# A change to a kernel

A Trainium2 kernel in Tile. Each change is traced through the code before it is run; then its result is given, and at the end why.

## The kernel

This version passes the check below. Parts that the changes do not touch are left out, as marked.

~~~python
from contextlib import ExitStack
from types import SimpleNamespace
import concourse.bass as bass
import concourse.tile as tile
from concourse import mybir
from concourse.masks import make_identity
from concourse._compat import with_exitstack
F32 = mybir.dt.float32
F32R = mybir.dt.float32r
I32 = mybir.dt.int32
AF = mybir.ActivationFunctionType
ALU = mybir.AluOpType
AX = mybir.AxisListType
PSUM = bass.MemoryType.PSUM
P = 128
D = 256
H = 16
HD = 16
HT = 8
G = 4
TG = G * P
# ... lines 22 to 24 left out
FP4_MAGIC = 2.0**22 - 64.0
FP4_LEAST = 1.25 * FP4_MAGIC
# ... lines 27 to 29 left out
def macaron_kernel(
# ... lines 31 to 46 left out
    gate: bass.AP,
    memories: bass.AP,
    memory_norms: bass.AP,
    w1_t: bass.AP,
    b1: bass.AP,
    w2_t: bass.AP,
    b2: bass.AP,
    out: bass.AP,
):
    nc = tc.nc
    NB, S, _ = x.shape
    NG = NB * S // TG
    GB = S // TG
    CB = S // P
    NI = w_gate.shape[0]
    NM = memories.shape[0]
    FF = w1_t.shape[1]
    NF = FF // P
    NV = HD + 1
    DCH = [(0, 128), (128, 128), (256, 128), (384, 128), (512, 96), (608, 96)]
    NHALF = NI // 2
    WP = 88
    x_v = x.rearrange("b s d -> (b s) d").rearrange("(g t p) d -> g p t d", t=G, p=P)
    out_v = out.rearrange("b s d -> (b s) d").rearrange("(g t p) d -> g p t d", t=G, p=P)
    const = ctx.enter_context(tc.tile_pool(name="const", bufs=1))
    xpool = ctx.enter_context(tc.tile_pool(name="xpool", bufs=1))
    xn_pool = ctx.enter_context(tc.tile_pool(name="xn_pool", bufs=1))
    ln_pool = ctx.enter_context(tc.tile_pool(name="ln_pool", bufs=2))
# ... lines 75 to 80 stand in the diff
    wu_n = raw.tile([WP, NI // WP, D], F32, name="wu_n")
    wg_v = w_gate.rearrange("(c p) k -> p c k", p=WP)
    wu_v = w_up.rearrange("(c p) k -> p c k", p=WP)
    for q in range(2):
        part = slice(4 * q, 4 * q + 4)
        nc.sync.dma_start(out=wg_n[:, part, :], in_=wg_v[:, part, :])
        nc.scalar.dma_start(out=wu_n[:, part, :], in_=wu_v[:, part, :])
    X = []
    for g in range(NG):
        xg = xpool.tile([P, G, D], F32, name=f"x_{g}")
        X.append(xg)
        if g == 0:
            nc.gpsimd.dma_start(out=xg, in_=x_v[g])
    wd_n = raw.tile([P, 2, NI], F32, name="wd_n")
    nc.scalar.dma_start(out=wd_n, in_=w_down.rearrange("(c p) k -> p c k", p=P))
    for g in range(1, NG):
        nc.sync.dma_start(out=X[g], in_=x_v[g])
    w1 = w_l1.tile([P, 2, FF], F32R, name="w1")
    w2 = w_l1.tile([P, NF, D], F32R, name="w2")
    b1c = w_l1.tile([P, NF], F32, name="b1c")
    nc.sync.dma_start(out=b1c, in_=b1.rearrange("(f p) -> p f", p=P))
    b2_r = w_l1.tile([P, D], F32R, name="b2_r")
    wq = w_l1.tile([P, 2, D], F32, name="wq")
    nc.sync.dma_start(out=wq, in_=wq_t.rearrange("(k p) n -> p k n", p=P))
    wkv = w_l1.tile([P, 2, 2 * D], F32, name="wkv")
    nc.sync.dma_start(out=wkv[:, :, 0:D], in_=wk_t.rearrange("(k p) n -> p k n", p=P))
# ... lines 107 to 114 stand in the diff
        nc.sync.dma_start(
            out=mem_d[:, :, m, :],
            in_=memories[m].rearrange("h d e -> (h d) e").rearrange("(c p) e -> p c e", p=P),
        )
        nc.sync.dma_start(
            out=nrm_d[:, :, m],
            in_=memory_norms[m].rearrange("h d -> (h d)").rearrange("(c p) -> p c", p=P),
        )
    ident = const.tile([P, P], F32, name="ident")
    make_identity(nc, ident)
    ones = const.tile([P, P], F32, name="ones")
    nc.gpsimd.memset(ones, 1.0)
    ones_r = const.tile([P, P], F32R, name="ones_r")
    nc.vector.tensor_copy(ones_r, ones)
    tri = const.tile([P, P], F32, name="tri")
    nc.gpsimd.affine_select(
        out=tri, in_=ones, pattern=[[1, P]], compare_op=ALU.is_ge, fill=0.0, base=0,
        channel_multiplier=-1,
    )
    blk8 = const.tile([P, HT], F32, name="blk8")
    nc.gpsimd.affine_select(
        out=blk8, in_=ones[:, 0:HT], pattern=[[-HD, HT]], compare_op=ALU.is_ge, fill=0.0, base=0,
        channel_multiplier=1,
    )
    nc.gpsimd.affine_select(
        out=blk8, in_=blk8, pattern=[[HD, HT]], compare_op=ALU.is_ge, fill=0.0, base=HD - 1,
        channel_multiplier=-1,
# ... lines 142 to 146 left out
    def order_keeper():
        last = {}
        def pin(ins):
            e = ins.ins.engine
            if e in last:
                tc.add_manual_dep(
                    ins.ins, last[e].name,
                    mybir.DependencyInfo(
                        mybir.DependencyClass.NoSync, mybir.DependencyReason.DATA
                    ),
                    reason="order",
                )
            if not loose:
                last[e] = ins.ins
            return ins
        def behind():
            st = ExitStack()
            for ins in last.values():
                st.enter_context(tc.issue_after(ins))
            return st
        return pin, behind
    loose = []
    pin, behind = order_keeper()
    def tile_stats(xt, mv):
        st = ln_pool.tile([P, 6], F32, tag="ln_s1", name="ln_s1")
        pin(nc.vector.bn_stats(out=st, in_=xt))
        pin(nc.vector.bn_aggr(out=mv, in_=st))
# ... lines 174 to 190 left out
    def statistics(sizes, dues):
        mv = ln_pool.tile([P, NG * G, 2], F32, tag="ln_mv", name="ln_mv")
        lr = ln_pool.tile([P, NG * G], F32, tag="ln_r", name="ln_r")
        lb = ln_pool.tile([P, NG * G], F32, tag="ln_b", name="ln_b")
        def work(g0, size):
            out = []
            for n in range(G * g0, G * (g0 + size)):
                out.append(lambda n=n: tile_stats(X[n // G][:, n % G, :], mv[:, n, :]))
            n = slice(G * g0, G * (g0 + size))
            terms = []
            def term(k):
                if not terms:
                    terms.extend(norm_terms(mv[:, n, :], lr[:, n], lb[:, n]))
                terms[k]()
            return out + [lambda k=k: term(k) for k in range(5)]
        first, plan = [], {}
        begun = g0 = 0
        for size in sizes:
# ... lines 209 to 212 left out
            if due <= begun:
                first += shares
            n, span = len(shares), due - begun
            for u in range(begun, due):
                plan[u] = shares[(u - begun) * n // span : (u + 1 - begun) * n // span]
            begun, g0 = due, g0 + size
# ... lines 219 to 231 stand in the diff
    NT = NG * G
    PLANS = {
        "start": ((1, 1, 2, 4, 4, 4), [max(0, G * (g - 1)) for g in range(NG)]),
        "fp4": ((2, 4, 4, 4, 2), [max(0, G * (g - 1)) for g in range(NG)]),
        "decay": ((2, 2, 4, 4, 4), [max(0, G * g - 5) for g in range(NG)]),
        "ternary": ((2, 2, 4, 4, 4), [max(0, g - 1) for g in range(NG)]),
# ... lines 238 to 242 left out
    def begin(kind, left):
        if kind not in begun:
            ln = statistics(*PLANS[kind])
            begun[kind] = [ln, list(ln.first)]
        ln, shares = begun[kind]
        for _ in range(-(-len(shares) // left)):
            shares.pop(0)()
        if left == 1:
            xn = xn_pool.tile([P, G, D], F32, tag="xn", name="xn")
            ln.normalize(xn, 0)
            begun[kind] = (ln, xn)
    def bias_rows(b, rows, pool):
        hi = pool.tile([P, D], F32R, tag="b_hi", name="b_hi")
        nc.vector.tensor_copy(hi, b)
        lo = pool.tile([P, D], F32, tag="b_lo", name="b_lo")
        nc.vector.tensor_tensor(lo, b, hi.bitcast(F32), ALU.subtract)
        top = pool.tile([P, D], F32, tag="b_top", name="b_top")
        nc.vector.tensor_scalar(top, hi.bitcast(F32), ident[:, 0:1], None, ALU.mult)
        nc.vector.scalar_tensor_tensor(rows, lo, ident[:, 1:2], top, ALU.mult, ALU.add)
    def fp4_scale(v, pool, mul, pin):
        vb = v.rearrange("p (b k) -> p b k", k=16)
        np_, nb, _ = vb.shape
        am = pool.tile([P, nb], F32, tag="q_am", name="q_am")[:np_]
        pin(nc.vector.tensor_reduce(am, vb, AX.X, ALU.max, apply_absolute_value=True))
        sc = pool.tile([P, nb], F32, tag="q_sc", name="q_sc")[:np_]
        pin(nc.vector.tensor_scalar(sc, am, -1.0 / 6.0, -1e-12, ALU.mult, ALU.min))
        rs = pool.tile([P, nb], F32, tag="q_rs", name="q_rs")[:np_]
        pin(nc.vector.tensor_scalar(rs, sc, -FP4_TIE, None, ALU.mult))
        pin(nc.vector.reciprocal(rs, rs))
        pin(mul.tensor_tensor(vb, vb, rs[:, :, None].to_broadcast([np_, nb, 16]), ALU.mult))
        return sc
    def fp4_round(v, sc, pool, mul, pin):
        vb = v.rearrange("p (b k) -> p b k", k=16)
        np_, nb, _ = vb.shape
        mg = pool.tile([P, nb * 16], F32, tag="q_mg", name="q_mg")[:np_]
        nc.scalar.activation(mg, v, AF.Abs, scale=FP4_MAGIC)
        pin(nc.vector.scalar_tensor_tensor(v, mg, FP4_LEAST, v, ALU.max, ALU.add))
        pin(nc.vector.scalar_tensor_tensor(v, mg, FP4_LEAST, v, ALU.max, ALU.subtract))
        pin(mul.tensor_tensor(vb, vb, sc[:, :, None].to_broadcast([np_, nb, 16]), ALU.mult))
    def transpose_group(src, dst, psum, tag, both_act=False, pin=lambda ins: ins):
        for k in range(2):
            pt = psum.tile([P, TG], F32, tag=tag, name="pt")
            for j in range(G):
                pin(
                    nc.tensor.transpose(
                        pt[:, j * P : (j + 1) * P], src[:, j, k * P : (k + 1) * P], ident
                    )
                )
            if k == 0 or both_act:
                nc.scalar.copy(dst[:, k, :], pt)
            else:
                pin(nc.vector.tensor_copy(dst[:, k, :], pt))
    def fp4_first(xn, mg, pool):
        v = xn.rearrange("p t d -> p (t d)")
        vb = v.rearrange("p (b k) -> p b k", k=16)
        nb = G * D // 16
        wide = [P, nb, 16]
        am = pool.tile([P, nb], F32, tag="q0_am", name="q_am")
        pin(nc.vector.tensor_reduce(am, vb, AX.X, ALU.max, apply_absolute_value=True))
        sc = pool.tile([P, nb], F32, tag="q0_sc", name="q_sc")
        pin(nc.vector.tensor_scalar(sc, am, -1.0 / 6.0, -1e-12, ALU.mult, ALU.min))
        rs = pool.tile([P, nb], F32, tag="q0_rs", name="q_rs")
        pin(nc.vector.tensor_scalar(rs, sc, -FP4_TIE, None, ALU.mult))
        pin(nc.vector.reciprocal(rs, rs))
        nc.gpsimd.tensor_tensor(vb, vb, rs[:, :, None].to_broadcast(wide), ALU.mult)
        nc.scalar.activation(mg, v, AF.Abs, scale=FP4_MAGIC)
        def round_it():
            for op in (ALU.add, ALU.subtract):
                pin(nc.vector.scalar_tensor_tensor(v, mg, FP4_LEAST, v, ALU.max, op))
            nc.gpsimd.tensor_tensor(vb, vb, sc[:, :, None].to_broadcast(wide), ALU.mult)
        return round_it
    wg = w_f0.tile([P, 2, NI], F32, name="wg")
    wu = w_f0.tile([P, 2, NI], F32, name="wu")
    wd = w_f0.tile([P, len(DCH), D], F32, name="wd")
    with (
        tc.tile_pool(name="prep_ps", bufs=2, space=PSUM, side="right") as prep_ps,
        tc.tile_pool(name="prep_pq", bufs=1, space=PSUM, side="right") as prep_pq,
# ... lines 320 to 325 stand in the diff
            wide = [np_, nb, 16]
            am = qp0[:np_, bank, at : at + nb]
            sp = qp0[:np_, bank, at + nb : at + 2 * nb]
            pin(nc.vector.tensor_reduce(am, vb, AX.X, ALU.max, apply_absolute_value=True))
            pin(nc.vector.tensor_scalar(sp, am, -1.0 / 6.0, -1e-12, ALU.mult, ALU.min))
            rs = prep_q.tile([P, nb], F32, tag="q_rs", name="q_rs")[:np_]
            pin(nc.vector.tensor_scalar(rs, sp, -FP4_TIE, None, ALU.mult))
            pin(nc.vector.reciprocal(rs, rs))
# ... lines 334 to 341 stand in the diff
                pin(nc.gpsimd.tensor_tensor(vb, vb, sc[:, :, None].to_broadcast(wide), ALU.mult))
            return round_part
        def half(src, q):
            return src[:, 4 * q : 4 * q + 4, :].rearrange("p c k -> p (c k)")
        def weights_turn(src, dst, q):
            for k in range(2):
                pt = prep_ps.tile([P, 4, WP], F32, tag="pt", name="pt")
                for c in range(4):
                    nc.tensor.transpose(
                        pt[:, c, :], src[:, 4 * q + c, k * P : (k + 1) * P], ident[:WP, :WP]
                    )
                nc.scalar.copy(
                    dst[:, k, q * NHALF : (q + 1) * NHALF], pt.rearrange("p c n -> p (c n)")
                )
        ln = statistics(*PLANS["start"])
        n_0 = G + 5
        round_g, round_u = scale_part(half(wg_n, 0), 0, 0), scale_part(half(wu_n, 0), 1, 0)
        for share in ln.first[:n_0]:
            share()
# ... lines 361 to 381 stand in the diff
            for c in range(2):
                nc.tensor.transpose(
# ... lines 384 to 442 stand in the diff
    def prep_ternary(w, raw_w, prep, ps, tag):
# ... lines 444 to 467 stand in the diff
    gneg = w_l1.tile([P, H], F32, name="gneg")
    gsr = w_l1.tile([P, 4, 2, 2], F32, name="gsr")
    def prep_memory(prep):
        b2_n = prep.tile([P, D], F32, tag="b_n", name="b2_n")
        nc.sync.dma_start(out=b2_n, in_=b2.partition_broadcast(P))
        bias_rows(b2_n, b2_r, prep)
# ... lines 474 to 478 left out
        nc.gpsimd.memset(nrmb, 0.0)
        nc.gpsimd.memset(dblk, 0.0)
        for c in range(2):
            nc.gpsimd.tensor_copy(dblk[:, c, c * HT : (c + 1) * HT], blk8)
            for m in range(NM):
                nc.gpsimd.tensor_scalar(
# ... lines 485 to 491 stand in the diff
            gsig.rearrange("p (c r e) -> p c r e", c=2, e=2),
        )
    def ffn_fp4(prepare, after):
        with ExitStack() as st:
            lnp = st.enter_context(tc.tile_pool(name="f0_ln", bufs=2))
            hp = st.enter_context(tc.tile_pool(name="f0_h", bufs=3))
            ps_t = st.enter_context(tc.tile_pool(name="f0_pt", bufs=2, space=PSUM))
            ps_h = st.enter_context(tc.tile_pool(name="f0_ph", bufs=2, space=PSUM))
            ps_o = st.enter_context(tc.tile_pool(name="f0_po", bufs=1, space=PSUM))
            ps_q = st.enter_context(tc.tile_pool(name="f0_pq", bufs=1, space=PSUM))
            xts, hs, hts = {}, {}, {}
            raw_w_stack, raw_w = ExitStack(), {}
            ln, xts[0] = begun.pop("fp4")
# ... lines 505 to 520 stand in the diff
                am, sp = qp[:, at : at + nb], qp[:, at + nb : at + 2 * nb]
                pin(nc.vector.tensor_reduce(am, vb, AX.X, ALU.max, apply_absolute_value=True))
                pin(nc.vector.tensor_scalar(sp, am, -1.0 / 6.0, -1e-12, ALU.mult, ALU.min))
                rs = pool.tile([P, nb], F32, tag="q_rs", name="q_rs")
# ... lines 525 to 598 stand in the diff
                ht = hts.pop(i)
                po = ps_o.tile([P, D], F32, tag="po", name="po")
                for c, (_, kn) in enumerate(DCH):
                    pin(
                        nc.tensor.matmul(
                            po,
                            lhsT=ht[:kn, c, :],
                            rhs=wd[:kn, c, :],
                            start=(c == 0),
                            stop=(c == len(DCH) - 1),
                        )
                    )
                pin(
                    nc.vector.scalar_tensor_tensor(
# ... lines 613 to 670 stand in the diff
            hp = st.enter_context(tc.tile_pool(name="f1_h", bufs=2))
            tp = st.enter_context(tc.tile_pool(name="f1_t", bufs=4))
            ps_t = st.enter_context(tc.tile_pool(name="f1_pt", bufs=2, space=PSUM))
            ps_h = st.enter_context(tc.tile_pool(name="f1_ph", bufs=4, space=PSUM))
            ps_o = st.enter_context(tc.tile_pool(name="f1_po", bufs=2, space=PSUM))
            xns, xts, hs = {}, {}, {}
            ln, xns[0] = begun.pop("ternary")
            loose.append("ternary")
            def norm(g):
                xn = xn_pool.tile([P, G, D], F32, tag="xn", name="xn")
                for j in range(G):
                    n = G * g + j
                    pin(
                        nc.vector.tensor_scalar(
                            xn[:, j, :], X[g][:, j, :], ln.mv[:, n, 0:1], ln.lr[:, n : n + 1],
                            ALU.subtract, ALU.mult,
                        )
                    )
                xns[g] = xn
            def norm_turn(g):
                xn = xns.pop(g)
                xh = lnp.tile([P, 2, TG], F32R, tag="xh", name="xh")
                xl = lnp.tile([P, 2, TG], F32R, tag="xl", name="xl")
                for k in range(2):
                    pt = ps_t.tile([P, TG], F32, tag="pt", name="pt")
                    for j in range(G):
                        nc.tensor.transpose(
                            pt[:, j * P : (j + 1) * P], xn[:, j, k * P : (k + 1) * P], ident
                        )
                    nc.scalar.copy(xh[:, k, :], pt)
                    pin(
                        nc.vector.tensor_tensor(
                            xl[:, k, :], pt, xh[:, k, :].bitcast(F32), ALU.subtract
                        )
                    )
                xts[g] = (xh, xl)
            def hidden(g, between):
# ... lines 708 to 732 left out
            def down(g):
                hh, hl = hs.pop(g)
                for j in range(G):
                    po = ps_o.tile([P, D], F32, tag="po", name="po")
# ... lines 737 to 772 left out
    def score_products(pin, kt, qz, sc, r):
        rows = slice(32 * r, 32 * r + 32)
# ... lines 775 to 781 left out
        at = ap.tile([P, 4, P], F32, tag="at", name="at")
# ... lines 783 to 807 left out
    def state_update(pin, pst, before, sp):
        after = sp.tile([P, 2, 2, HD], F32, tag="state", name="state")
# ... lines 810 to 824 left out
    def recalled(pin, qs, before, py):
        for m in range(2):
            for r in range(4):
                rows = slice(32 * r, 32 * r + 32)
# ... lines 829 to 853 left out
    def whole(pin, dst, parts):
        for n, (lhsT, rhs) in enumerate(parts):
            pin(
                nc.tensor.matmul(
                    dst, lhsT=lhsT, rhs=rhs, start=n == 0, stop=n == len(parts) - 1
                )
            )
    def attn_decay(after):
        with ExitStack() as st:
# ... lines 863 to 868 left out
            ps_s = st.enter_context(tc.tile_pool(name="a0_ps", bufs=4, space=PSUM))
            ps_m = st.enter_context(tc.tile_pool(name="a0_pm", bufs=2, space=PSUM))
# ... lines 871 to 874 left out
            def norm(g):
                xn = xn_pool.tile([P, G, D], F32, tag="xn", name="xn")
                ln.normalize(xn, g)
                xns[g] = xn
            def norm_turn(g):
                xt = lnp.tile([P, 2, TG], F32, tag="xt", name="xt")
                transpose_group(xns.pop(g), xt, ps_b, "pb", both_act=True, pin=pin)
                qz = lnp.tile([P, 2, 2, TG], F32, tag="qz", name="qz")
                qg = lnp.tile([P, 2, TG], F32, tag="qg", name="qg")
                kt = lnp.tile([P, 2, TG], F32, tag="kt", name="kt")
                proj[g] = (xt, qz, qg, kt)
# ... lines 886 to 920 left out
                pkv = ps_b.tile([P, 2, D], F32, tag="pb", name="pkv")
# ... lines 922 to 968 left out
                        sc = ps_s.tile([P, 2, 2 * P], F32, tag="sc", name="sc")
# ... lines 970 to 1029 left out
    def attn_memory(after):
        with ExitStack() as st:
            lnp = st.enter_context(tc.tile_pool(name="a1_ln", bufs=2))
            bp = st.enter_context(tc.tile_pool(name="a1_b", bufs=GB + 2))
# ... lines 1034 to 1037 left out
            ps_s = st.enter_context(tc.tile_pool(name="a1_ps", bufs=4, space=PSUM))
# ... lines 1039 to 1047 left out
            def norm(g):
                xn = xn_pool.tile([P, G, D], F32, tag="xn", name="xn")
                ln.normalize(xn, g)
                xns[g] = xn
            def norm_turn(g, banks, both_act=True):
                xt = bp.tile([P, 2, TG], F32, tag="xt", name="xt")
                xn = xns.pop(g)
                for k in range(2):
                    pt = bank(banks[k], [P, TG], "pt")
                    for j in range(G):
                        pin(
                            nc.tensor.transpose(
                                pt[:, j * P : (j + 1) * P], xn[:, j, k * P : (k + 1) * P], ident
                            )
                        )
                    if k == 0 or both_act:
                        nc.scalar.copy(xt[:, k, :], pt)
                    else:
                        pin(nc.vector.tensor_copy(xt[:, k, :], pt))
                sq = bp.tile([P, 2, TG], F32, tag="sq", name="sq")
                sk = bp.tile([P, 2, TG], F32, tag="sk", name="sk")
                proj[g] = (xt, sq, sk)
# ... lines 1070 to 1127 left out
                def total():
                    tot = cp.tile([NR, 1], F32, tag="tot", name="tot")
                    pin(nc.vector.tensor_copy(tot, gs_[0][:NR]))
                    for su in gs_[1:]:
                        pin(nc.vector.tensor_tensor(tot, tot, su[:NR], ALU.add))
                    pin(nc.vector.tensor_scalar(sb, ones[:NR, :], tot, None, ALU.mult))
# ... lines 1134 to 1232 left out
            for i in range(n + 5):
# ... lines 1234 to 1236 left out
                if i == 0:
                    waiting = []
                    for u in range(min(GB + 1, NG)):
                        norm_turn(u, (2, 3), False)
                        if u < GB and u + 1 < NG:
                            xns[u + 1] = xn_pool.tile([P, G, D], F32, tag="xn", name="xn")
                        for v in range(G if u < GB else 1):
                            pp = ps_s.tile([P, TG], F32, tag="sc", name="pq" if v % 2 else "pk")
                            waiting.append((project(u, v // 2, v % 2 == 1, pp), u, v))
                            if u < GB and u + 1 < NG:
                                ln.normalize(xns[u + 1], u + 1, v)
                            if len(waiting) > 1 or u == GB:
                                elu, *at_ = waiting.pop(0)
# ... lines 1250 to 1252 left out
                        if u:
                            if waiting and waiting[0][1] == u - 1:
                                waiting.pop(0)[0]()
# ... lines 1256 to 1274 left out
                        scs[r] = ps_s.tile([P, 2, 2 * P], F32, tag="sc", name="sc")
# ... lines 1276 to 1425 left out
    gamma = np.ascontiguousarray(inputs["L0_attn_gamma_raw"])
# ... lines 1427 to 1462 left out
~~~

## The check

Each version is built for the chip and then run in the instruction-level simulator with its race detector on. The run must end, and the outputs must be finite and agree with the reference within bounds. A version can fail by a data race, a semaphore race, a deadlock, NaN or inf, wrong values, a read of memory that it has not written, or a refusal by the build. The simulator fills memory that was never written with NaN and refuses most reads of bytes that still belong to an earlier tile. Tile gives a tile its slot at its first write; tiles of one tag take their slots in the order in which the code first writes them, while other ready work may be reordered; a deadlock over slots is found when the kernel is built. The race detector takes semaphore waits and drains, with what follows from them, as order. Queue order serves between TensorE's matmuls and transposes, except in the row-tile case below; on another engine it does not order a compute instruction's write after an earlier compute instruction's read, whatever the distance. It also counts as data races, when nothing orders them, two engines on one PSUM bank and 32-partition quadrant, reads included; two matmuls from different row tiles of one tiling mode into one bank and quadrant; and two Pool instructions in which different Q7 cores both read or both write the same 16 partitions, the cores being counted from each operand's start partition. A wait on an engine's compute instruction covers its earlier compute instructions. Most reads of SBUF or PSUM bytes last written under another tensor's name are refused, padding included.

## Change 1, to the kernel above

~~~diff
--- before.py
+++ after.py
@@ -75,6 +75,14 @@
     w_l1 = ctx.enter_context(tc.tile_pool(name="w_l1", bufs=1))
     f0_stack = ExitStack()
     w_f0 = f0_stack.enter_context(tc.tile_pool(name="w_f0", bufs=1))
+    a0_stack = ExitStack()
+    w_a0 = a0_stack.enter_context(tc.tile_pool(name="w_a0", bufs=1, side="right"))
+    A0 = SimpleNamespace()
+    A0.lng = w_a0.tile([P, H + 2], F32, name="lng")
+    nc.scalar.dma_start(out=A0.lng[:, 0:H], in_=gamma.partition_broadcast(P))
+    nc.scalar.dma_start(out=A0.lng[:, H : H + 2], in_=gamma_rep.rearrange("(m p) -> p m", p=P))
+    gsig = w_l1.tile([P, H], F32, name="gsig")
+    nc.scalar.dma_start(out=gsig, in_=gate.partition_broadcast(P))
     raw_stack = ExitStack()
     raw = raw_stack.enter_context(tc.tile_pool(name="raw", bufs=1, side="right"))
     wg_n = raw.tile([WP, NI // WP, D], F32, name="wg_n")
@@ -107,8 +115,6 @@
     nc.sync.dma_start(out=wkv[:, :, D : 2 * D], in_=wv_t.rearrange("(k p) n -> p k n", p=P))
     wo = w_l1.tile([P, 2, D], F32, name="wo")
     nc.sync.dma_start(out=wo, in_=wo_t.rearrange("(k p) n -> p k n", p=P))
-    gsig = w_l1.tile([P, H], F32, name="gsig")
-    nc.sync.dma_start(out=gsig, in_=gate.partition_broadcast(P))
     mem_d = w_l1.tile([P, 2, NM, HD], F32, name="mem_d")
     nrm_d = w_l1.tile([P, 2, NM], F32, name="nrm_d")
     for m in range(NM):
@@ -219,13 +225,19 @@
         def advance(u):
             for share in plan.get(u, ()):
                 share()
-        def normalize(dst, g, only=None):
+        def normalize(dst, g, only=None, pin=lambda ins: ins):
             for j in range(G) if only is None else (only,):
                 n = G * g + j
-                nc.scalar.activation(
-                    dst[:, j, :], X[g][:, j, :], AF.Identity, bias=lb[:, n : n + 1]
-                )
-                nc.scalar.activation(dst[:, j, :], dst[:, j, :], AF.Copy, scale=lr[:, n : n + 1])
+                pin(
+                    nc.scalar.activation(
+                        dst[:, j, :], X[g][:, j, :], AF.Identity, bias=lb[:, n : n + 1]
+                    )
+                )
+                pin(
+                    nc.scalar.activation(
+                        dst[:, j, :], dst[:, j, :], AF.Copy, scale=lr[:, n : n + 1]
+                    )
+                )
         return SimpleNamespace(
             mv=mv, lr=lr, first=first, advance=advance, normalize=normalize
         )
@@ -320,6 +332,46 @@
         tc.tile_pool(name="prep_q", bufs=2, side="right") as prep_q,
     ):
         qp0 = prep_pq.tile([P, 2, 512], F32, name="qp0")
+        mg0 = prep_pq.tile([P, 1024], F32, name="mg0")
+        A0.dec = w_a0.tile([P, 4, 4, P], F32, name="dec")
+        A0.gq = w_a0.tile([P, 2, P], F32, name="gq")
+        A0.gk = w_a0.tile([P, H], F32, name="gk")
+        A0.gs = w_a0.tile([P, 2], F32, name="gs")
+        pin(nc.scalar.activation(gsig, gsig, AF.Sigmoid))
+        ea = prep_q.tile([P, H + 2], F32, name="ea", bufs=1)
+        pin(nc.scalar.activation(ea, A0.lng, AF.Abs))
+        pin(nc.scalar.activation(ea, ea, AF.Exp, scale=-1.0))
+        pin(nc.scalar.activation(ea, ea, AF.Ln, bias=1.0))
+        nc.vector.scalar_tensor_tensor(A0.lng, A0.lng, 0.0, ea, ALU.min, ALU.subtract)
+        ii = prep_q.tile([P, P], I32, name="ii", bufs=1)
+        df = prep_q.tile([P, P], F32, name="df", bufs=1)
+        nc.gpsimd.iota(ii, pattern=[[1, P]], base=0, channel_multiplier=-1)
+        nc.vector.tensor_copy(df, ii)
+        nc.vector.tensor_scalar(df, df, 0.0, None, ALU.max)
+        ii2 = prep_q.tile([P, P], I32, name="ii2", bufs=1)
+        tf = prep_q.tile([P, P], F32, name="tf", bufs=1)
+        nc.gpsimd.iota(ii2, pattern=[[1, P]], base=1, channel_multiplier=0)
+        nc.vector.tensor_copy(tf, ii2)
+        ii3 = prep_q.tile([P, 1], I32, name="ii3", bufs=1)
+        sf = prep_q.tile([P, 1], F32, name="sf", bufs=1)
+        nc.gpsimd.iota(ii3, pattern=[[0, 1]], base=P - 1, channel_multiplier=-1)
+        nc.vector.tensor_copy(sf, ii3)
+        def decays():
+            pin(nc.scalar.activation(A0.gk, A0.lng[:, 0:H], AF.Exp, scale=sf))
+            pin(nc.scalar.activation(A0.gs, A0.lng[:, H : H + 2], AF.Exp, scale=float(P)))
+            for m in range(2):
+                pin(
+                    nc.scalar.activation(
+                        A0.gq[:, m, :], tf, AF.Exp, scale=A0.lng[:, H + m : H + m + 1]
+                    )
+                )
+            for h in range(H):
+                pin(
+                    nc.scalar.activation(
+                        A0.dec[:, h % HT // 2, h // HT * 2 + h % 2, :], df, AF.Exp,
+                        scale=A0.lng[:, h : h + 1],
+                    )
+                )
         def scale_part(v, bank, at):
             vb = v.rearrange("p (b k) -> p b k", k=16)
             np_, nb, _ = vb.shape
@@ -334,8 +386,10 @@
             sc = prep_q.tile([P, nb], F32, tag="q_sc", name="q_sc", bufs=3)[:np_]
             nc.scalar.copy(sc, sp)
             pin(nc.gpsimd.tensor_tensor(vb, vb, rs[:, :, None].to_broadcast(wide), ALU.mult))
-            def round_part():
-                mg = prep_q.tile([P, nb * 16], F32, tag="q_mg", name="q_mg")[:np_]
+            def round_part(mg=None):
+                if mg is None:
+                    mg = prep_q.tile([P, nb * 16], F32, tag="q_mg", name="q_mg")
+                mg = mg[:np_]
                 nc.scalar.activation(mg, v, AF.Abs, scale=FP4_MAGIC)
                 for op in (ALU.add, ALU.subtract):
                     pin(nc.vector.scalar_tensor_tensor(v, mg, FP4_LEAST, v, ALU.max, op))
@@ -361,21 +415,25 @@
         xn = xn_pool.tile([P, G, D], F32, tag="xn", name="xn")
         ln.normalize(xn, 0)
         begun["fp4"] = (ln, xn)
-        round_g()
+        decays()
+        round_g(mg0)
         weights_turn(wg_n, wg, 0)
-        round_u()
+        round_u(mg0)
         weights_turn(wu_n, wu, 0)
         round_x = scale_part(xn.rearrange("p t d -> p (t d)"), 0, 128)
         round_g = scale_part(half(wg_n, 1), 1, 128)
-        round_x()
+        round_x(mg0)
         round_u = scale_part(half(wu_n, 1), 0, 256)
         round_g()
         weights_turn(wg_n, wg, 1)
         round_u()
         weights_turn(wu_n, wu, 1)
         start_later = ln.first[n_0:]
+    wd_sc = {}
+    def prep_down_scale(c):
+        wd_sc[c] = fp4_scale(wd_n[:, c, :], raw, nc.gpsimd, pin)
     def prep_down(c):
-        fp4_round(wd_n[:, c, :], fp4_scale(wd_n[:, c, :], raw, nc.vector, pin), raw, nc.gpsimd, pin)
+        fp4_round(wd_n[:, c, :], wd_sc.pop(c), raw, nc.gpsimd, pin)
     def prep_down_turn(ps, tag):
         for i, (k0, kn) in enumerate(DCH):
             pt = ps.tile([P, D], F32, tag=tag, name="ptd")
@@ -384,59 +442,27 @@
                     pt[:kn, c * P : (c + 1) * P], wd_n[:, c, k0 : k0 + kn], ident
                 )
             nc.scalar.copy(wd[:kn, i, :], pt[:kn, :])
-    a0_stack = ExitStack()
-    A0 = SimpleNamespace()
     def load_a0():
-        w_a0 = a0_stack.enter_context(tc.tile_pool(name="w_a0", bufs=1, side="right"))
         A0.wqkv = w_a0.tile([P, 2, 3 * D], F32, name="wqkv")
         A0.ow = w_a0.tile([P, 2, D], F32, name="ow")
         A0.bq = w_a0.tile([P, 2], F32, name="bq")
         A0.bk = w_a0.tile([P, 2], F32, name="bk")
         A0.bv2 = w_a0.tile([P, D], F32R, name="bv2")
         A0.ob2 = w_a0.tile([P, D], F32R, name="ob2")
-        A0.lng = w_a0.tile([P, H + 2], F32, name="lng")
-        A0.dec = w_a0.tile([P, 4, 4, P], F32, name="dec")
-        A0.gq = w_a0.tile([P, 2, P], F32, name="gq")
-        A0.gk = w_a0.tile([P, H], F32, name="gk")
-        A0.gs = w_a0.tile([P, 2], F32, name="gs")
         A0.bqp = w_a0.tile([P, 2, 2], F32, name="bqp")
         nc.sync.dma_start(out=A0.wqkv, in_=wqkv_t.rearrange("(k p) n -> p k n", p=P))
         nc.sync.dma_start(out=A0.ow, in_=out_w_t.rearrange("(k p) n -> p k n", p=P))
         nc.sync.dma_start(out=A0.bq, in_=wqkv_b[0:D].rearrange("(m p) -> p m", p=P))
         nc.sync.dma_start(out=A0.bk, in_=wqkv_b[D : 2 * D].rearrange("(m p) -> p m", p=P))
-        nc.sync.dma_start(out=A0.lng[:, 0:H], in_=gamma.partition_broadcast(P))
-        nc.sync.dma_start(out=A0.lng[:, H : H + 2], in_=gamma_rep.rearrange("(m p) -> p m", p=P))
     def prep_decay(prep):
         for b, rows in ((wqkv_b[2 * D : 3 * D], A0.bv2), (out_b, A0.ob2)):
             bn = prep.tile([P, D], F32, tag="b_n", name="b_n")
             nc.sync.dma_start(out=bn, in_=b.partition_broadcast(P))
             bias_rows(bn, rows, prep)
-        ea = prep.tile([P, H + 2], F32, tag="ea", name="ea")
-        nc.scalar.activation(ea, A0.lng, AF.Abs)
-        nc.scalar.activation(ea, ea, AF.Exp, scale=-1.0)
-        nc.scalar.activation(ea, ea, AF.Ln, bias=1.0)
-        nc.vector.scalar_tensor_tensor(A0.lng, A0.lng, 0.0, ea, ALU.min, ALU.subtract)
-        ii = prep.tile([P, P], I32, tag="ii", name="ii")
-        df = prep.tile([P, P], F32, tag="df", name="df")
-        nc.gpsimd.iota(ii, pattern=[[1, P]], base=0, channel_multiplier=-1)
-        nc.vector.tensor_copy(df, ii)
-        nc.vector.tensor_scalar(df, df, 0.0, None, ALU.max)
-        for h in range(H):
-            d_h = A0.dec[:, h % HT // 2, h // HT * 2 + h % 2, :]
-            nc.scalar.activation(d_h, df, AF.Exp, scale=A0.lng[:, h : h + 1])
-            nc.gpsimd.tensor_tensor(d_h, d_h, tri, ALU.mult)
-        ii2 = prep.tile([P, P], I32, tag="ii2", name="ii2")
-        tf = prep.tile([P, P], F32, tag="tf", name="tf")
-        nc.gpsimd.iota(ii2, pattern=[[1, P]], base=1, channel_multiplier=0)
-        nc.vector.tensor_copy(tf, ii2)
-        for m in range(2):
-            nc.scalar.activation(A0.gq[:, m, :], tf, AF.Exp, scale=A0.lng[:, H + m : H + m + 1])
-        ii3 = prep.tile([P, 1], I32, tag="ii3", name="ii3")
-        sf = prep.tile([P, 1], F32, tag="sf", name="sf")
-        nc.gpsimd.iota(ii3, pattern=[[0, 1]], base=P - 1, channel_multiplier=-1)
-        nc.vector.tensor_copy(sf, ii3)
-        nc.scalar.activation(A0.gk, A0.lng[:, 0:H], AF.Exp, scale=sf)
-        nc.scalar.activation(A0.gs, A0.lng[:, H : H + 2], AF.Exp, scale=float(P))
+        for r in range(4):
+            for me in range(4):
+                d_h = A0.dec[:, r, me, :]
+                nc.gpsimd.tensor_tensor(d_h, d_h, tri, ALU.mult)
         for e in range(2):
             nc.vector.tensor_scalar(A0.bqp[:, e, :], A0.bq, pm[:, e : e + 1], None, ALU.mult)
         nc.vector.tensor_scalar(A0.bk, A0.bk, QK_SCALE, None, ALU.mult)
@@ -444,24 +470,32 @@
         n0 = w.shape[1]
         n = n0 * w.shape[2]
         ab = prep.tile([P, 1], F32, tag="t_ab", name="t_ab")
-        nc.vector.tensor_reduce(
-            ab, raw_w.rearrange("p k n -> p (k n)"), AX.X, ALU.add, apply_absolute_value=True
-        )
-        pa = ps.tile([P, 1], F32, tag=tag, name="pa")
-        nc.tensor.matmul(pa, lhsT=ones, rhs=ab, start=True, stop=True)
         rc = prep.tile([P, 1], F32, tag="t_rc", name="t_rc")
-        nc.vector.tensor_scalar(rc, pa, 1.0 / (P * n), 1e-8, ALU.mult, ALU.max)
-        nc.vector.reciprocal(rc, rc)
-        for q in range(2):
+        def sums():
+            pin(
+                nc.vector.tensor_reduce(
+                    ab, raw_w.rearrange("p k n -> p (k n)"), AX.X, ALU.add,
+                    apply_absolute_value=True,
+                )
+            )
+        def total():
+            pa = ps.tile([P, 1], F32, tag=tag, name="pa")
+            pin(nc.tensor.matmul(pa, lhsT=ones, rhs=ab, start=True, stop=True))
+            pin(nc.vector.tensor_scalar(rc, pa, 1.0 / (P * n), 1e-8, ALU.mult, ALU.max))
+            pin(nc.vector.reciprocal(rc, rc))
+        def rounded(q):
             part = slice(q * n0 // 2, (q + 1) * n0 // 2)
             wf = raw_w[:, part, :].rearrange("p k n -> p (k n)")
             lo = prep.tile([P, n // 2], F32, tag="t_lo", name="t_lo")
-            nc.vector.tensor_scalar(wf, wf, rc, None, ALU.mult)
-            nc.vector.tensor_scalar(lo, wf, -0.5, None, ALU.is_lt)
-            nc.vector.scalar_tensor_tensor(
-                w[:, part, :].rearrange("p k n -> p (k n)"), wf, 0.5, lo,
-                ALU.is_gt, ALU.subtract,
+            pin(nc.vector.tensor_scalar(wf, wf, rc, None, ALU.mult))
+            pin(nc.vector.tensor_scalar(lo, wf, -0.5, None, ALU.is_lt))
+            pin(
+                nc.vector.scalar_tensor_tensor(
+                    w[:, part, :].rearrange("p k n -> p (k n)"), wf, 0.5, lo,
+                    ALU.is_gt, ALU.subtract,
+                )
             )
+        return sums, total, lambda: rounded(0), lambda: rounded(1)
     memb = w_l1.tile([P, 2, NM, 2, HD], F32, name="memb")
     nrmb = w_l1.tile([P, 2, 4, 2, NM, 2], F32, name="nrmb")
     dblk = w_l1.tile([P, 2, 32], F32, name="dblk")
@@ -485,7 +519,6 @@
                     nrmb[:, c, :, c, m, :], blk8.rearrange("p (r e) -> p r e", e=2),
                     nrm_d[:, c, m : m + 1], 1.0, ALU.mult, ALU.mult,
                 )
-        nc.scalar.activation(gsig, gsig, AF.Sigmoid)
         nc.vector.tensor_scalar(gneg, gsig, -1.0, 1.0, ALU.mult, ALU.add)
         nc.vector.tensor_copy(
             gsr.rearrange("p r c e -> p c r e"),
@@ -505,16 +538,9 @@
             qp = ps_q.tile([P, 1024], F32, name="qp")
             def norm(g):
                 xn = xn_pool.tile([P, G, D], F32, tag="xn", name="xn")
-                ln.normalize(xn, g)
+                ln.normalize(xn, g, pin=pin)
                 xts[g] = xn
-            def norm_scale(g):
-                xn = xts[g]
-                xts[g] = (xn, scale(xn.rearrange("p t d -> p (t d)"), lnp, NI + 88))
-            def norm_turn(g):
-                xn = xts[g][0] if g else xts[g]
-                xt = lnp.tile([P, 2, TG], F32, tag="xt", name="xt")
-                transpose_group(xn, xt, ps_t, "pt", both_act=True, pin=pin)
-                xts[g] = xt
+            copies = []
             def scale(v, pool, at):
                 vb = v.rearrange("p (b k) -> p b k", k=16)
                 _, nb, _ = vb.shape
@@ -525,74 +551,72 @@
                 pin(nc.vector.tensor_scalar(rs, sp, -FP4_TIE, None, ALU.mult))
                 pin(nc.vector.reciprocal(rs, rs))
                 sc = pool.tile([P, nb], F32, tag="q_sc", name="q_sc")
-                nc.scalar.copy(sc, sp)
+                copies.append(lambda: pin(nc.scalar.copy(sc, sp)))
                 pin(
                     nc.gpsimd.tensor_tensor(
                         vb, vb, rs[:, :, None].to_broadcast([P, nb, 16]), ALU.mult
                     )
                 )
                 return sc
-            def round_(parts):
-                for v, sc, mg in parts:
-                    nc.scalar.activation(mg, v, AF.Abs, scale=FP4_MAGIC)
-                    for op in (ALU.add, ALU.subtract):
+            def magnitudes(v, mg):
+                pin(nc.scalar.activation(mg, v, AF.Abs, scale=FP4_MAGIC))
+            def round_(v, sc, mg):
+                for op in (ALU.add, ALU.subtract):
+                    pin(nc.vector.scalar_tensor_tensor(v, mg, FP4_LEAST, v, ALU.max, op))
+                vb = v.rearrange("p (b k) -> p b k", k=16)
+                pin(
+                    nc.gpsimd.tensor_tensor(
+                        vb, vb, sc[:, :, None].to_broadcast(list(vb.shape)), ALU.mult
+                    )
+                )
+            def turn_products(xn):
+                xt = lnp.tile([P, 2, TG], F32, tag="xt", name="xt")
+                pts = []
+                for k in range(2):
+                    pt = ps_t.tile([P, TG], F32, tag="pt", name="pt")
+                    for j in range(G):
                         pin(
-                            nc.vector.scalar_tensor_tensor(v, mg, FP4_LEAST, v, ALU.max, op)
-                        )
-                    vb = v.rearrange("p (b k) -> p b k", k=16)
-                    pin(
-                        nc.gpsimd.tensor_tensor(
-                            vb, vb, sc[:, :, None].to_broadcast(list(vb.shape)), ALU.mult
-                        )
-                    )
-            def x_part(g):
-                xn, sc = xts[g]
-                mg = lnp.tile([P, G * D], F32, tag="q_mg", name="q_mg", bufs=1)
-                return xn.rearrange("p t d -> p (t d)"), sc, mg
-            def hidden(i):
+                            nc.tensor.transpose(
+                                pt[:, j * P : (j + 1) * P], xn[:, j, k * P : (k + 1) * P], ident
+                            )
+                        )
+                    pts.append(pt)
+                def copied():
+                    for k, pt in enumerate(pts):
+                        pin(nc.scalar.copy(xt[:, k, :], pt))
+                return xt, copied
+            def products(i, q, w, ps):
                 g, j = divmod(i, G)
-                xt = xts[g]
-                h = hp.tile([P, NI], F32, tag="h", name="h")
-                for q in range(2):
-                    cols = slice(q * NHALF, (q + 1) * NHALF)
-                    pg = ps_h.tile([P, NHALF], F32, tag="pg", name="pg", bufs=1)
-                    pu = ps_h.tile([P, NHALF], F32, tag="pu", name="pu")
-                    for w, ps in ((wg, pg), (wu, pu)):
-                        if j == 3 and q == 1 and w is wu and g + 1 < NG:
-                            norm_turn(g + 1)
-                        for k in range(2):
-                            pin(
-                                nc.tensor.matmul(
-                                    ps,
-                                    lhsT=xt[:, k, j * P : (j + 1) * P],
-                                    rhs=w[:, k, cols],
-                                    start=(k == 0),
-                                    stop=(k == 1),
-                                )
-                            )
-                    sg = hp.tile([P, NHALF], F32, tag="sg", name="sg")
-                    pin(nc.scalar.activation(sg, pg, AF.Silu))
-                    pin(nc.vector.tensor_tensor(h[:, cols], sg, pu, ALU.mult))
-                hs[i] = h
-            def rounding(i):
-                parts = []
-                if i % G == 2 and i // G + 1 < NG:
-                    parts.append(x_part(i // G + 1))
-                if i:
-                    parts.append((*hs[i - 1], qp[:, 0:NI]))
-                round_(parts)
+                for k in range(2):
+                    pin(
+                        nc.tensor.matmul(
+                            ps,
+                            lhsT=xts[g][:, k, j * P : (j + 1) * P],
+                            rhs=w[:, k, q * NHALF : (q + 1) * NHALF],
+                            start=(k == 0),
+                            stop=(k == 1),
+                        )
+                    )
+            def gated(h, q, pg, pu):
+                sg = hp.tile([P, NHALF], F32, tag="sg", name="sg")
+                pin(nc.scalar.activation(sg, pg, AF.Silu))
+                pin(
+                    nc.vector.tensor_tensor(
+                        h[:, q * NHALF : (q + 1) * NHALF], sg, pu, ALU.mult
+                    )
+                )
             def turn(i):
                 h, _ = hs.pop(i)
                 ht = hp.tile([P, len(DCH), P], F32, tag="ht", name="ht")
                 pa = ps_t.tile([P, 4, P], F32, tag="pt", name="pt")
                 for c in range(4):
                     pin(nc.tensor.transpose(pa[:, c, :], h[:, c * P : (c + 1) * P], ident))
-                nc.scalar.copy(ht[:, 0:4, :], pa)
+                pin(nc.scalar.copy(ht[:, 0:4, :], pa))
                 pb = ps_t.tile([P, 2, P], F32, tag="pt", name="pt")
                 for c in range(2):
                     k0, kn = DCH[4 + c]
                     pin(nc.tensor.transpose(pb[:kn, c, :], h[:, k0 : k0 + kn], ident))
-                nc.scalar.copy(ht[:96, 4:6, :], pb[:96])
+                pin(nc.scalar.copy(ht[:96, 4:6, :], pb[:96]))
                 hts[i] = ht
             def down(i):
                 g, j = divmod(i, G)
@@ -613,58 +637,86 @@
                         X[g][:, j, :], po, 0.5, X[g][:, j, :], ALU.mult, ALU.add
                     )
                 )
-            def first(i):
+            def prepared(i):
+                if i < 2:
+                    prep_down_scale(i)
+                if 1 <= i < 3:
+                    prep_down(i - 1)
+                if i == 2:
+                    prep_down_turn(ps_t, "pt")
+                    raw_stack.close()
+                    load_a0()
+                elif i == 5:
+                    with tc.tile_pool(name="prep_a0", bufs=1) as prep, behind():
+                        prep_decay(prep)
+                for k, i0 in enumerate((6, 13)):
+                    w = (w1, w2)[k]
+                    if i == i0:
+                        pool = raw_w_stack.enter_context(tc.tile_pool(name="raw_w", bufs=1))
+                        raw_w[0] = pool.tile(list(w.shape), F32, name="raw_w")
+                        nc.sync.dma_start(
+                            out=raw_w[0], in_=(w1_t, w2_t)[k].rearrange("(k p) n -> p k n", p=P)
+                        )
+                        raw_w[1] = prep_ternary(w, raw_w[0], pool, ps_o, "po")
+                    if i0 + 2 <= i < i0 + 6:
+                        raw_w[1][i - i0 - 2]()
+                    if i == i0 + 5:
+                        raw_w_stack.close()
+                if i == 20:
+                    with tc.tile_pool(name="prep_m", bufs=1) as prep, behind():
+                        prep_memory(prep)
+            for i in range(NT + 3):
                 g, j = divmod(i, G)
+                ahead = g + 1 < NG
+                h = hp.tile([P, NI], F32, tag="h", name="h") if i < NT else None
                 if i == 0:
-                    norm_turn(0)
-                if i < NG * G:
-                    hidden(i)
+                    xts[0], copied = turn_products(xts[0])
+                    copied()
+                for q in range(2):
+                    if i < NT:
+                        pg = ps_h.tile([P, NHALF], F32, tag="pg", name="pg", bufs=1)
+                        pu = ps_h.tile([P, NHALF], F32, tag="pu", name="pu")
+                        products(i, q, wg, pg)
+                        if q == 1 and j == 3 and ahead:
+                            xts[g + 1], copied = turn_products(xts[g + 1][0])
+                        products(i, q, wu, pu)
+                        gated(h, q, pg, pu)
+                    if q == 0:
+                        while copies:
+                            copies.pop(0)()
+                    elif i < NT and j == 3 and ahead:
+                        copied()
+                    if 0 < i <= NT and q == (1 if j == 3 else 0):
+                        magnitudes(hs[i - 1][0], qp[:, 0:NI])
                 if prepare and i == 0:
                     for share in start_later:
                         share()
-                rounding(i)
-                if i < NG * G:
-                    hs[i] = (hs[i], scale(hs[i], hp, NI))
-                if g + 1 < NG:
-                    if j == 0:
-                        norm(g + 1)
-                    elif j == 1:
-                        norm_scale(g + 1)
-                ln.advance(i)
-                if NT - 18 <= i < NT - 2:
-                    begin(after, NT - 2 - i)
+                if i < NT and j == 2 and ahead:
+                    xn, sc = xts[g + 1]
+                    v = xn.rearrange("p t d -> p (t d)")
+                    mg = lnp.tile([P, G * D], F32, tag="q_mg", name="q_mg", bufs=1)
+                    magnitudes(v, mg)
+                    round_(v, sc, mg)
+                if 0 < i <= NT:
+                    round_(*hs[i - 1], qp[:, 0:NI])
+                if i < NT and j == 0 and ahead:
+                    norm(g + 1)
+                if 0 <= i - 2 < NT:
+                    turn(i - 2)
+                if i < NT:
+                    hs[i] = (h, scale(h, hp, NI))
+                    if j == 1 and ahead:
+                        xn = xts[g + 1]
+                        xts[g + 1] = (
+                            xn, scale(xn.rearrange("p t d -> p (t d)"), lnp, NI + 88)
+                        )
+                    ln.advance(i)
+                    if NT - 18 <= i < NT - 2:
+                        begin(after, NT - 2 - i)
+                if 0 <= i - 3 < NT:
+                    down(i - 3)
                 if prepare:
-                    if i < 2:
-                        prep_down(i)
-                    if i == 1:
-                        prep_down_turn(ps_t, "pt")
-                        raw_stack.close()
-                        load_a0()
-                    elif i == 5:
-                        with tc.tile_pool(name="prep_a0", bufs=1) as prep, behind():
-                            prep_decay(prep)
-                    elif i in (6, 9):
-                        w_t, rows = ((w1, w1_t), (w2, w2_t))[i // 9]
-                        pool = raw_w_stack.enter_context(tc.tile_pool(name="raw_w", bufs=1))
-                        raw_w[0] = pool.tile(list(w_t.shape), F32, name="raw_w")
-                        nc.sync.dma_start(
-                            out=raw_w[0], in_=rows.rearrange("(k p) n -> p k n", p=P)
-                        )
-                    elif i in (8, 11):
-                        with tc.tile_pool(name="prep_f1", bufs=1) as prep, behind():
-                            prep_ternary((w1, w2)[i // 11], raw_w[0], prep, ps_o, "po")
-                        raw_w_stack.close()
-                    elif i == 12:
-                        with tc.tile_pool(name="prep_m", bufs=1) as prep, behind():
-                            prep_memory(prep)
-            n = NG * G
-            for i in range(n + 3):
-                if i <= n:
-                    first(i)
-                if 0 <= i - 2 < n:
-                    turn(i - 2)
-                if 0 <= i - 3 < n:
-                    down(i - 3)
+                    prepared(i)
     def ffn_ternary(last, after=None):
         with ExitStack() as st:
             lnp = st.enter_context(tc.tile_pool(name="f1_ln", bufs=2))
~~~

### Trace

1. Hunks in order.
 - Pools: `w_a0` opens early on the right, below `raw`. `A0.lng` [P,18] and `gsig` load on the scalar queue.
 - `gsig` load removed from the sync queue.
 - `normalize` takes a `pin`.
 - Prep block: new PSUM tile `mg0` [P,1024]; decay tiles, `ea`, iotas, and `decays()`.
 - `round_part` takes an optional `mg`.
 - Rounds now use `mg0`. `prep_down` splits into `prep_down_scale(c)` (tags `q_am`, `q_sc`, `q_rs` in `raw`) and `prep_down(c)` (tag `q_mg`).
 - `load_a0` and `prep_decay` shrink; the `tri` multiply stays, over [r, me].
 - `prep_ternary` returns four closures, and the Sigmoid leaves `prep_memory`.
 - `ffn_fp4`: deferred `copies`, `magnitudes`, `turn_products`, `products`, `gated`, `prepared`, a rewritten main loop.

2. Early loads. `A0.lng[:, 0:H]` and `A0.lng[:, H:H+2]` cover 16 + 2 = 18 columns, the whole tile, before `AF.Abs` reads it. `gsig` is filled by its DMA before the in-place Sigmoid, and `prep_memory` reads it afterwards without a second Sigmoid. Each value is written once under its own name.

3. PSUM in the prep block. `pt` is 4×88 = 352 fp32, one bank, two buffers: 2 banks. `qp0` is 1024 fp32: 2 banks. `mg0` is 1024 fp32: 2 banks. The sum is 6 of 8. `mg0[:np_]` is written by ScalarE in fp32 and read by VectorE as `in0`, with `v` in SBUF as `in1`: one PSUM tensor input, which the Trainium skill's PSUM page allows. Widths: `half(wg_n, 0)` is 4×256 = 1024 on 88 partitions, and `xn` is 4×256 = 1024 on 128. Each Abs writes the exact partitions that its round reads, so no stale bytes enter.

4. `decays()`. `sf`, `tf` and `df` are written by VectorE before the call in trace order. Indices `h % 8 // 2` run 0..3, and `h // 8 * 2 + h % 2` gives 0,1 for h < 8 and 2,3 above, so the 16 blocks of `dec` are all written once. `prep_decay` multiplies the same 16 blocks by `tri`, in loops r, me of 4×4. The scale operands are [P,1]. Correct.

5. `prep_ternary`. `raw_w[1]` is a tuple of four; for i0 = 6 the indices at i = 8..11 are 0..3, and i = 11 = i0+5 closes the stack after the fourth. For i0 = 13 they run at 15..18, closing at 18. `ab` and `rc` are written by `sums` and `total` before `rounded`. `total` takes the `po` slot at i = 9, between `down(6)` and `down(7)`, each of which finishes its tile within its own call. No hold-over there.

6. Deferred `copies`. At i = 0, `scale` writes `sp` in `qp` columns 748..791 (NI = 704, nb = 44). The copy into `sc` is traced at i = 1, q = 0, before `round_(*hs[0], ...)`. The next write of those columns is `scale` at i = 1, after the copy, so Tile orders it as a write after a read. At j = 1 two entries queue, both popped at j = 2, q = 0, before `round_(v, sc, mg)`. The last, from i = 63, is popped at i = 64. The closure variables are local to each `scale` call. Could `q_sc` in `hp` run short? It has 3 slots with two live at most. That closes.

7. `h` slots. `hp` has three buffers. h(i) is first written at step i; h(i-3) was last read by `turn(i-3)` at step i-1. Free in time. `pg` has one buffer and `pu` two, with `gated` reading both before the next q. For `pt`, `turn_products` at j = 3 takes both slots; `copied()` is traced after `gated` in the same trip, before `turn` asks for another. The ScalarE Silu between waits on the `pg` matmuls, and not on `copied()`. No cycle.

8. PSUM in `ffn_fp4`: pt 2, pg 1, pu 2, po 1, qp 2 = 8 banks. Exactly full, as the tile shapes give.

9. Weight-down prep. The question is what the split does to the slots of `raw`. The pool is `tc.tile_pool(name="raw", bufs=1, side="right")`. `fp4_scale` makes `sc = pool.tile([P, nb], F32, tag="q_sc", name="q_sc")` with no `bufs` of its own, so `q_sc` has one slot in `raw`. The calls are:
 - i = 0: `prep_down_scale(0)` writes q_sc#0, kept in `wd_sc[0]`.
 - i = 1: `if i < 2: prep_down_scale(1)` comes first and writes q_sc#1.
 - i = 1, afterwards: `if 1 <= i < 3: prep_down(i - 1)` runs `fp4_round(wd_n[:, 0, :], wd_sc.pop(0), ...)`, whose last line reads q_sc#0.
 Before the change, each c's scale and round were in one call, so #0 was read before #1 was written.

10. Can the scheduler escape by running `prep_down(0)` first? q_sc#1's first write is `pin(nc.vector.tensor_scalar(sc, am, ...))`. It needs the slot, which is released only after every accessor of q_sc#0, including the GpSimd multiply in `fp4_round`. That multiply needs `v` from the two `pin(nc.vector.scalar_tensor_tensor(v, mg, ...))`. `pin` adds an edge from each pinned instruction to the last pinned one on its engine, and `last[e]` is updated while `loose` is empty. The only printed append, `loose.append("ternary")`, is in `ffn_ternary`; with the raw weights still pending, this is the first layer. So those two VectorE instructions are chained behind the q_sc#1 write. The cycle is: q_sc#1 write → release of q_sc#0 → GpSimd multiply → VectorE rounding → (pin) q_sc#1 write.

11. Does another line break it? `am` and `rs` are also single-slot, but their readers lie inside `fp4_scale`, so they turn over. The `q_sc` in `prep_q` has `bufs=3` but belongs to another pool. `raw` is closed only at i = 2. Nothing printed frees the slot earlier.

12. Space: the reservation of `w_a0` during `raw` grows by roughly 20 KiB, and with `FF` and other lines left out the total cannot be formed; no printed line shows an overflow.

13. Weighing. Prep PSUM, decays, ternary closures and deferred copies all close. The one fault is the single `q_sc` slot of `raw`, held by a reader that is traced and pinned after the next tile's first write. It holds on every schedule, and slot allocation meets it when the kernel is built, before any data could go wrong. The forecast is a deadlock.

Verdict before the run: it deadlocks (chance of passing: 4 in 100).

### Result

The version deadlocked.

~~~text
DeadlockException: Deadlock detected!
Tile b_n_878 (needed by I-879, InstDMACopy from kernel.py::460) is waiting for a slot of tag 'b_n' (without tag= or offset=, a tile's tag is its name) of pool 'prep_a0' (bufs=1); all of that tag's slots are held by b_n_869.
Tile pu_658 (needed by I-661, InstMatmult from kernel.py::592) is waiting for a slot of tag 'pu' (without tag= or offset=, a tile's tag is its name) of pool 'f0_ph' (bufs=2); all of that tag's slots are held by pu_559, pu_571.
Tile q_sc_546 (needed by I-547, InstTensorScalarPtr from kernel.py::280) is waiting for a slot of tag 'q_sc' (without tag= or offset=, a tile's tag is its name) of pool 'raw' (bufs=1); all of that tag's slots are held by q_sc_491.
If the tiles on a line above must be live at the same time, raise bufs= for their tag or give some of them another tag.
  line 1511, in kernel: with tile.TileContext(nc) as tc:
~~~

## Trying a fix

Steps 9 and 10 found it: `q_sc_546`, due in I-547, waits for the one `q_sc` slot of `raw`, held by `q_sc_491`. The `pu` and `b_n` lines follow from the blocked pinned VectorE chain. Both scales must live together, so `q_sc` needs two slots.

~~~diff
--- before.py
+++ after.py
@@ -277,5 +277,5 @@
         am = pool.tile([P, nb], F32, tag="q_am", name="q_am")[:np_]
         pin(nc.vector.tensor_reduce(am, vb, AX.X, ALU.max, apply_absolute_value=True))
-        sc = pool.tile([P, nb], F32, tag="q_sc", name="q_sc")[:np_]
+        sc = pool.tile([P, nb], F32, tag="q_sc", name="q_sc", bufs=2)[:np_]
         pin(nc.vector.tensor_scalar(sc, am, -1.0 / 6.0, -1e-12, ALU.mult, ALU.min))
         rs = pool.tile([P, nb], F32, tag="q_rs", name="q_rs")[:np_]
~~~

Only two weight-down scales exist, so the second takes its own slot and the pinned rounding of the first can follow; `q_mg` and `q_rs` still turn over in order. The cost is one more 44-element row, 176 bytes a partition before padding, in `raw`. Left-out lines keep the space total open, and the deadlock may have hidden a later fault in the rewritten loop. Both risks look small. Chance of passing: 82 in 100.

The patched version passed the check.

The run confirms that the second slot ends the deadlock and that nothing behind it fails the check; the patched version was not run on a chip. The patch removes the cycle itself, adds no wait and costs one slot in `raw`. "Both scales must live together" holds only for the order in `prepared`: calling `prep_down(i - 1)` before `prep_down_scale(i)` would likely also break the cycle.

## Why change 1 failed

The rule is the check's own: a tile gets its slot at its first write, and the slots of one tag are filled in the order of the code. While `loose` is empty, `pin` puts each pinned instruction behind the last pinned one on its engine, so a pinned instruction that waits for a slot stops every later pinned instruction there. Here these include the VectorE roundings for which the GpSimd multiply that frees the slot must wait. Before the change `prep_down` nested the scale in the call of the round, so each scale was read before the next was written.

On a chip. The build stops while the instructions are being ordered, so no program exists and nothing reaches a chip.

On a chip. The build stops while the instructions are being ordered, so no program exists and nothing reaches a chip.

The trace in hindsight. The forecast was right, and by the real cause. Step 9 found the single slot and the order of the two calls; step 10 decided it by showing that `pin` forbids the scheduler to run the round first. Step 2's "Each value is written once" is wrong but harmless: `gsig` and `A0.lng` are each rewritten in place, in an order that Tile keeps. Step 12 left the space total open because the value of `FF` and other lines are not printed; the patched version holds the same allocations and one slot more, and it passed, so that doubt is settled. Step 1's "Rounds now use `mg0`" is too broad: the later `round_g()` and `round_u()` still take a `q_mg` tile of `prep_q`. Step 4's "The scale operands are [P,1]" is wrong for `A0.gs`, whose scale is the immediate `float(P)`. Neither touches the verdict.

To carry over. When a change splits one call into a producer and a later consumer, count the live tiles of each tag against its `bufs` (the pool's, if the tile has no `bufs` of its own), and check whether pinned engine order or data dependences put the next producer's first write ahead of the last reader of the tile in the slot, or ahead of an instruction for which that reader waits.
